# Four-layer graph network: two graph convolutions, gated message passing, grouped graph convolution

A Trainium2 kernel in raw Bass, and a series of changes to it. Each change is traced through the code, then its result is given.

Stage A normalises and convolves four graphs a step through two layers and leaves the result in `x2`; its first eight steps run alone, and the later ones are cut into five pieces that ride along with stage B. Stage B sends four streams through `L` gated message-passing layers, one item per slot, each engine working at fixed lags in `slot_b`. Stage C applies the grouped graph convolution over node slots, after `m2` and `n2` are zeroed and refilled by DMA. The tensor engine multiplies into PSUM banks, ACT evacuates and applies functions, DVE and the pool handle statistics and elementwise work, and SP issues loads. Counted semaphores order the engines, including an engine against its own earlier writes.

## The inputs

The reference program's inputs, by name, type and shape:

~~~text
x: float32 [128, 128, 128]
adj: float32 [128, 128, 128]
nodemask: float32 [128, 128]
L0_gnn_W: float32 [128, 128]
L0_gnn_bias: float32 [128]
L0_gnn_prelu_a: float32 []
L1_gnn_weight: float32 [128, 128]
L1_gnn_bias: float32 [128]
L2_gnn_weight: float32 [5, 128, 128]
L2_gnn_w_ih: float32 [384, 128]
L2_gnn_w_hh: float32 [384, 128]
L2_gnn_b_ih: float32 [384]
L2_gnn_b_hh: float32 [384]
L3_gnn_W1: float32 [5, 128, 256]
L3_gnn_b1: float32 [5, 256]
L3_gnn_W2: float32 [5, 256, 128]
L3_gnn_b2: float32 [5, 128]
L3_gnn_fusion_w: float32 [5]
~~~

## The kernel

This version passes the check below. Parts that the changes do not touch are left out, as marked.

~~~python
from contextlib import ExitStack
import concourse.bass as bass
from concourse import mybir
ALU = mybir.AluOpType
ACT = mybir.ActivationFunctionType
F32 = mybir.dt.float32
BF16 = mybir.dt.bfloat16
F16 = mybir.dt.float16
AX_X = mybir.AxisListType.X
P = 128
EPS = 1e-5
RUNS = [[(0, 25)], [(0, 9)], [(0, 1), (9, 6)], [(6, 3), (12, 3)], [(3, 3), (9, 3)]]
SIZES = [sum(n for _, n in runs) for runs in RUNS]
OFFS = [sum(SIZES[:g]) for g in range(len(SIZES))]
SLOTS = sum(SIZES)
NODES = SIZES[0]
NG = len(RUNS)
SQ = [n * n for n in SIZES]
SQ_OFFS = [sum(SQ[:g]) for g in range(NG)]
def graph_stack_kernel(nc, x, adj, nodemask, w0, bias0, prelu_a, w1, bias1, gw, w_ih, w_hh,
                       b_ih, b_hh, l3_w1, l3_b1, l3_w2, l3_b2, fusion_w, out):
    B, N, D = x.shape
    L = gw.shape[0]
    G4 = 4
    STEPS_A = B // G4
    STREAMS = 4
    ROUNDS = B // (STREAMS * G4)
    GROUPS = B // G4
    ITEMS = GROUPS * L
    TURN = STREAMS * L
    EARLY, LAST_LAG = 13, 22
    ALONE, PIECES = 8, 5
    SLOTS_A = PIECES * (STEPS_A + 4 - ALONE)
    assert SLOTS_A == (ROUNDS - 1) * TURN
    REST = 6
    GC = 16
    STEPS_C = B // GC
    PAIRS = GC // 2
    QUADS = GC // G4
    QN = G4 * NODES
    ROWS_LO = 32
    ADDED = SLOTS - NODES
    GATE = 3 * D
    HC = l3_w1.shape[2] // P
    CS = GC * SLOTS
    SMALL = 6 + NG + NG * HC
    assert N == P and D == P
    an_dram = nc.dram_tensor("an_dram", (B, sum(SQ)), F32, kind="Internal").ap()
# ... lines 49 to 52 left out
    with ctx:
        def sem(name):
            return ctx.enter_context(nc.semaphore(name))
        def sb(name, shape, dt=F32, scope=ctx):
            return scope.enter_context(nc.sbuf_tensor(name, shape, dt))
# ... lines 58 to 72 left out
        eps = sb("eps", [P, GC])
        minus = sb("minus", [P, GC])
        twice_s = sb("twice_s", [P, 1])
        twice_b = sb("twice_b", [P, 1])
# ... lines 77 to 83 left out
        psum = ctx.enter_context(nc.psum_tensor("psum", [P, 8 * 512], F32))
# ... lines 85 to 87 left out
        ADJR = [sb(f"adjr{p}", [P, G4 * N]) for p in range(2)]
        shared = sb("shared", [P, SHARED])
        used = [0]
        def part(shape, dt=F32):
            w = shape[1] * (2 if dt == F16 else 4) // 4
            used[0] += w
            assert used[0] <= SHARED
            return shared[0:shape[0], used[0] - w:used[0]].bitcast(dt)
        HXP = [part([P, 2 * G4 * D], F16) for p in range(2)]
        HTP = [part([P, 2 * G4 * N], F16) for p in range(2)]
        A16 = [part([P, G4 * N], F16) for s in range(STREAMS)]
        HT = [part([P, G4 * N]) for s in range(STREAMS)]
        PT_HI = [part([P, G4 * N], F16) for p in range(2)]
        PT_LO = [part([P, G4 * N], F16) for p in range(2)]
        RT_AT = used[0]
        RT = [part([P, G4 * N]) for p in range(2)]
        ZW = [part([P, G4 * N]) for p in range(2)]
        ZH = [part([P, G4 * N]) for p in range(2)]
        HNP = [part([P, 2 * G4 * D], F16) for p in range(2)]
        HT_HI, HT_LO = [t[:, 0:G4 * N] for t in HTP], [t[:, G4 * N:2 * G4 * N] for t in HTP]
        FTP = [part([P, 2 * G4 * N], F16) for p in range(2)]
        FNP = [part([P, 2 * G4 * D], F16) for p in range(2)] + HXP
        X_OF = [HXP[0], HXP[1], HNP[0], HNP[1]]
        prep0 = RT_AT
        used[0] = 0
        XQ = [part([P, QUADS * D]) for i in range(2)]
        SP_T = part([P, CS])
        STQ = part([P, QUADS * 6])
        MVQ = part([P, QUADS * 2])
        VEQ = part([P, QUADS])
        RSQ = part([P, QUADS])
        OT = part([P, GC * NODES])
        OA = part([P, GC * ADDED])
        HID = [part([P, CS]) for c in range(HC)]
        TT = part([P, CS])
        TN = part([P, PAIRS * P])
# ... lines 124 to 127 left out
        def pieces(t, at=0):
            at = [at]
            def piece(width, rows=P):
                at[0] += width
                return t[0:rows, at[0] - width:at[0]]
            return piece
# ... lines 134 to 148 left out
        adj25 = prep(NODES * NODES)
        deg, deg0, dinv = prep(SLOTS), prep(SLOTS), prep(SLOTS)
        cmp_a = v2[:, 0:sum(SQ)]
        tile = pieces(m2)
        ADJ = [tile(G4 * N) for i in range(4)]
        X0 = [tile(G4 * D) for i in range(4)]
        YT0 = tile(G4 * N)
        WS0 = [tile(G4 * D) for i in range(2)]
        tile = pieces(n2)
        ADJT = [tile(G4 * N) for i in range(4)]
        X1 = [tile(G4 * D) for i in range(4)]
        YT1 = tile(G4 * N)
        WS1 = [tile(G4 * D) for i in range(2)]
        bias_kn = [tile(G4 * D // 2).bitcast(BF16)[0:BIAS_K, :] for i in range(2)]
        ones_k = tile(P // 2).bitcast(BF16)[0:BIAS_K, :]
        tile = pieces(X3[1])
        ST0, ST1 = tile(G4 * 6), tile(G4 * 6)
        MV0, MV1 = [tile(G4 * 2) for i in range(2)], [tile(G4 * 2) for i in range(2)]
        NM1 = [tile(G4) for i in range(2)]
        VE0, VE1 = tile(G4), tile(G4)
        RS0, RS1 = [tile(G4) for i in range(2)], [tile(G4) for i in range(2)]
        assert QUADS * D == G4 * D and N == D
        YB = [sb(f"yb{s}", [P, G4 * D]) for s in range(STREAMS)]
        STB = [sb(f"stb{s}", [P, G4 * 6]) for s in range(STREAMS)]
        MVB = [sb(f"mvb{s}", [P, G4 * 2]) for s in range(STREAMS)]
        VEB = [sb(f"veb{s}", [P, G4]) for s in range(STREAMS)]
        RSB = [sb(f"rsb{s}", [P, G4]) for s in range(STREAMS)]
        NMB = [sb(f"nmb{s}", [P, G4]) for s in range(STREAMS)]
        w_ld_tr = sem("w_ld_tr")
        w_ld_raw = sem("w_ld_raw")
        w_ld_a25 = sem("w_ld_a25")
        w_ld_fw = sem("w_ld_fw")
        w_ld_w0, w_ld_w1 = sem("w_ld_w0"), sem("w_ld_w1")
        w_ld_bias = sem("w_ld_bias")
        w_ld_v = sem("w_ld_v")
        w_bias_hi = sem("w_bias_hi")
        w_bias = sem("w_bias")
# ... lines 186 to 194 left out
        w_v = sem("w_v")
        w_exp = sem("w_exp")
        l3_v = sem("l3_v")
        l3_pow = sem("l3_pow")
        an_st = sem("an_st")
        m2_zero = sem("m2_zero")
        n2_zero = sem("n2_zero")
        l3_ld = sem("l3_ld")
        a_ld = [sem(f"a_ld{i}") for i in range(4)]
        a_tadj = sem("a_tadj")
        a_adjT = sem("a_adjT")
        a_y0, a_yT0, a_z0 = sem("a_y0"), sem("a_yT0"), sem("a_z0")
        a_y1, a_yT1, a_z1 = sem("a_y1"), sem("a_yT1"), sem("a_z1")
        a_up, a_xu, a_w0 = sem("a_up"), sem("a_xu"), sem("a_w0")
        a_w1 = sem("a_w1")
        a_bs0, a_mv0, a_ve0, a_rs0 = sem("a_bs0"), sem("a_mv0"), sem("a_ve0"), sem("a_rs0")
        a_bs1, a_mv1, a_ve1, a_rs1 = sem("a_bs1"), sem("a_mv1"), sem("a_ve1"), sem("a_rs1")
        a_nmn, a_nm1 = sem("a_nmn"), sem("a_nm1")
        a_x1, a_x2 = sem("a_x1"), sem("a_x2")
        b_lda = [sem(f"b_lda{p}") for p in range(2)]
        b_tr = [sem(f"b_tr{p}") for p in range(2)]
        b_a16, b_sxh, b_sxl, b_h0 = sem("b_a16"), sem("b_sxh"), sem("b_sxl"), sem("b_h0")
        b_hth, b_htl = sem("b_hth"), sem("b_htl")
        b_at, b_ph, b_pl = sem("b_at"), sem("b_ph"), sem("b_pl")
        b_R, b_hn, b_I, b_Z = sem("b_R"), sem("b_hn"), sem("b_I"), sem("b_Z")
        b_r, b_z, b_t1, b_t2, b_n = sem("b_r"), sem("b_z"), sem("b_t1"), sem("b_t2"), sem("b_n")
        b_zh, b_q, b_h = sem("b_zh"), sem("b_q"), sem("b_h")
        b_fh, b_fl, b_ye, b_ym, b_y = sem("b_fh"), sem("b_fl"), sem("b_ye"), sem("b_ym"), sem("b_y")
        b_tf = [sem(f"b_tf{p}") for p in range(2)]
        b_bs, b_mv, b_ve, b_rs, b_nm = sem("b_bs"), sem("b_mv"), sem("b_ve"), sem("b_rs"), sem("b_nm")
        b_nmn, b_x3, b_x3h = sem("b_nmn"), sem("b_x3"), sem("b_x3h")
        c_ldx = [sem(f"c_ldx{i}") for i in range(4)]
        c_s, c_st = sem("c_s"), sem("c_st")
        c_h = [sem(f"c_h{c}") for c in range(HC)]
        c_rh = [sem(f"c_rh{c}") for c in range(HC)]
        c_t, c_tt, c_tts, c_n, c_tn = sem("c_t"), sem("c_tt"), sem("c_tts"), sem("c_n"), sem("c_tn")
        c_o, c_ro, c_add, c_f = sem("c_o"), sem("c_ro"), sem("c_add"), sem("c_f")
# ... lines 232 to 236 left out
        def run_a(eng, role, after):
            for k in range(ALONE):
                role(k, k % 4, lambda lag: 0 <= k - lag < STEPS_A)
                after(k)
        def piece_of(t):
            if not 0 <= t < SLOTS_A:
                return None
            k = ALONE + t // PIECES
            return t % PIECES, k, k % 4, lambda lag: 0 <= k - lag < STEPS_A
        def item(j, it):
            at = it + j // TURN
            if isinstance(at, int) and not 0 <= at < ROUNDS:
                return None
            return j % TURN // STREAMS, j % STREAMS, at
        def run_b(slot):
            def body(it, slots):
                for j in slots:
                    slot(lambda lag: item(j - lag, it), it * TURN + j)
# ... lines 255 to 258 left out
        def nth(x):
            l, s, it = x
            return it * TURN + (l * STREAMS + s + 1)
        def gth(x):
            l, s, it = x
            return it * STREAMS + (s + 1)
        def late(x):
            l, s, it = x
            return it * (TURN - STREAMS) + ((l - 1) * STREAMS + s + 1)
        def turned(x):
            l, s, it = x
            return it * (16 * TURN // 2) + 16 * (l * STREAMS // 2 + s // 2 + 1)
        def turned_last(x):
            l, s, it = x
            return it * (16 * STREAMS // 2) + 16 * (s // 2 + 1)
        def reach(eng, signal, value):
            if not (isinstance(value, int) and value <= 0):
                eng.wait_ge(signal, value)
        def halves(t):
            w = G4 * D
            return t[:, 0:w], t[:, w:2 * w]
        def of_group(t, x):
            l, s, it = x
            return t[:, bass.ds(it * (STREAMS * G4 * D) + s * G4 * D, G4 * D)]
        def a_bank(part, k):
            return bank[5] if part == 1 else bank[7] if part == 0 and k == ALONE else bank[4]
        N_B, I_B, P_B, R_B, Z_B, C_B = bank[0], bank[1], bank[2], bank[3], bank[6], bank[7]
        def run_c(step, slot=None):
            def rest(k):
                first = TURN + 4 + k * REST
                for j in range(first, min(first + REST, TURN + LAST_LAG)):
                    slot(lambda lag: item(j - lag, ROUNDS - 1), (ROUNDS - 1) * TURN + j)
            for k in range(STEPS_C + 2):
                has = lambda lag: 0 <= k - lag < STEPS_C
                if slot is None:
                    step(k, has)
                else:
                    step(k, has, rest)
        def wait_apart(eng, signal, value):
            eng.wait_ge(w_ident, 2)
            eng.wait_ge(signal, value)
        def slots(t, g):
            return t.rearrange("p (s c) -> p s c", c=SLOTS)[:, :, OFFS[g]:OFFS[g] + SIZES[g]]
        def slots2(lo, g):
            two = psum[:, lo * 512:(lo + 2) * 512].rearrange("p (b x) -> p b x", b=2)[:, :, 0:GC // 2 * SLOTS]
            return two.rearrange("p b (s c) -> p b s c", c=SLOTS)[:, :, :, OFFS[g]:OFFS[g] + SIZES[g]]
        def by_group(lo, g):
            second = 0 < g < NG - 1
            c = GC * (OFFS[g] - NODES) if second else GC * NODES if g else 0
            return bank[lo + second][:, c:c + GC * SIZES[g]]
        def grp(t, g):
            return t[:, GC * OFFS[g]:GC * (OFFS[g] + SIZES[g])]
        def per_graph(ap, g):
            return ap.rearrange("p (s n) -> p s n", n=SIZES[g])
        def cols(t, i):
            return t[:, i * P:(i + 1) * P]
        def v4(t):
            return t.rearrange("p (s d) -> p s d", s=G4)
        @block.sync
        def _(sp):
            def load_a(k):
                if k >= 4:
                    sp.wait_ge(a_xu, k - 3)
                m = k % 4
                sp.dma_start(v4(ADJ[m][:, :]), adj_nm[:, k * G4:(k + 1) * G4, :]).then_inc(a_ld[m], 16)
                sp.dma_start(v4(X0[m][:, :]), x_nm[:, k * G4:(k + 1) * G4, :]).then_inc(a_ld[m], 16)
# ... lines 325 to 345 left out
            def load_b(s, it):
                q = it * STREAMS + s
                sp.dma_start(v4(ADJR[s % 2][:, :]), adj_nm[:, bass.ds(q * G4, G4), :]).then_inc(b_lda[s % 2], 16)
# ... lines 349 to 374 left out
            def load_blocks(t):
                if t == AN_AT:
                    sp.wait_ge(l3_v, L3_AN)
                    sp.dma_start(an_dram, anT[:, :]).then_inc(an_st, 16)
                if t == M2_LOAD:
                    sp.wait_ge(an_st, 16)
                    sp.wait_ge(m2_zero, ZERO_PARTS)
                if t == N2_LOAD:
                    sp.wait_ge(n2_zero, ZERO_PARTS)
                if M2_LOAD <= t:
                    for dst, src in in_m2[(t - M2_LOAD) * M2_PER:(t - M2_LOAD + 1) * M2_PER]:
                        sp.dma_start(dst, src).then_inc(l3_ld, 16)
                if N2_LOAD <= t:
                    for dst, src in in_n2[(t - N2_LOAD) * N2_PER:(t - N2_LOAD + 1) * N2_PER]:
                        sp.dma_start(dst, src).then_inc(l3_ld, 16)
            def blocks(t):
                return t[:, :].rearrange("p (g c) -> p g c", c=P)
# ... lines 392 to 394 left out
            def load_v(i):
                g = i // 2
                if i == 0:
                    sp.wait_ge(l3_v, L3_AN)
                if i % 2 == 0:
                    sp.dma_start(v1[:, g * HC * P:(g + 1) * HC * P], l3_w1[g]).then_inc(w_ld_v, 16)
                else:
                    sp.dma_start(v2[:, g * HC * P:(g + 1) * HC * P].rearrange("p (c d) -> p c d", c=HC),
                                 l3_w2[g].rearrange("(c p) d -> p c d", p=P)).then_inc(w_ld_v, 16)
            def load_c(k, some=range(G4)):
                sp.wait_ge(b_x3, (k + 1) * GC // G4)
                sp.wait_ge(b_x3h, (k + 1) * GC // G4)
                xv = x2[0:NODES, k * GC * D:(k + 1) * GC * D].rearrange("p (q t d) -> p q t d", t=G4, d=D)
                for t in some:
                    sp.dma_start(X3Q[k % 4][t * NODES:(t + 1) * NODES, :].rearrange("p (q d) -> p q d", d=D),
                                 xv[:, :, t, :]).then_inc(c_ldx[k % 4], 16)
# ... lines 411 to 462 left out
            def store_q(k):
                sp.wait_ge(c_yq, k + 1)
                for t in range(G4):
                    sp.dma_start(out_nm[0:NODES, k * GC + t:(k + 1) * GC:G4, :],
                                 XQ[k % 2][t * NODES:(t + 1) * NODES, :].rearrange("p (q d) -> p q d", d=D))\
                      .then_inc(c_outq[k % 2], 16)
# ... lines 469 to 481 left out
        def _(pool):
# ... lines 483 to 487 left out
            nc.gpsimd.memset(eps[:, :], EPS).then_inc(w_consts, 1)
            nc.gpsimd.memset(minus[:, :], -1.0).then_inc(w_consts, 1)
            nc.gpsimd.memset(ones_row[:, :], 1.0).then_inc(w_consts, 1)
            nc.gpsimd.memset(ones_k, 1.0 / BIAS_ROWS).then_inc(w_consts, 1)
# ... lines 492 to 494 left out
            nc.gpsimd.memset(twice_s[0:NODES, :], 1.0).then_inc(w_twice, 1)
            nc.gpsimd.memset(twice_b[0:NODES, :], EPS).then_inc(w_twice, 1)
            def rstd(mv, ve, rs, n, s_mv, at, s_ve, s_rs):
                pool.wait_ge(s_mv, at)
                nc.gpsimd.tensor_tensor(ve[:, :], mv.rearrange("p (s t) -> p s t", t=2)[:, :, 1],
                                        eps[:, 0:n], ALU.add).then_inc(s_ve, 1)
                pool.wait_ge(s_ve, at)
                nc.gpsimd.tensor_tensor(rs, ve[:, :], half[:, 0:n], ALU.pow).then_inc(s_rs, 1)
            def second_scale(k, p):
                rstd(MV1[p][:, :], VE1, RS1[p][:, :], G4, a_mv1, k - 3, a_ve1, a_rs1)
                nc.gpsimd.tensor_tensor(NM1[p][:, :], MV1[p][:, 0:2 * G4:2], minus[:, 0:G4], ALU.mult)\
                  .then_inc(a_nmn, 1)
                pool.wait_ge(a_rs1, k - 3)
                pool.wait_ge(a_nmn, k - 3)
                nc.gpsimd.tensor_tensor(NM1[p][:, :], NM1[p][:, :], RS1[p][:, :], ALU.mult)\
                  .then_inc(a_nm1, 1)
            def first_scale(k, p):
                rstd(MV0[p][:, :], VE0, RS0[p][:, :], G4, a_mv0, k - 1, a_ve0, a_rs0)
            def apply_x1(k, m, p):
                pool.wait_ge(a_rs0, k - 1)
                for i in range(G4):
                    last = nc.gpsimd.tensor_scalar(cols(X1[(m - 2) % 4], i), cols(WS0[p], i),
                                                   MV0[p][:, 2 * i:2 * i + 1], RS0[p][:, i:i + 1],
                                                   ALU.subtract, ALU.mult)
                last.then_inc(a_x1, 1)
            def step_a(k, m, has):
                p = m % 2
                if has(2):
                    first_scale(k, p)
                    apply_x1(k, m, p)
                if has(4):
                    second_scale(k, p)
            run_a(pool, step_a, lambda k: None)
            def piece_a(part, k, m, has):
                p = m % 2
                if part == 0 and has(4):
                    second_scale(k, p)
                if part == 1 and has(2):
                    first_scale(k, p)
                if part == 2 and has(2):
                    apply_x1(k, m, p)
            def degrees(t):
                i = t // PIECES * 2 + t % PIECES - 3 - 2 * POW_AT
                if t % PIECES >= 3 and 0 <= i < L3_POWS:
                    if i == 0:
                        pool.wait_ge(l3_v, L3_DEG)
                    c0, c1 = i * 4, min(i * 4 + 4, SLOTS)
                    nc.gpsimd.tensor_tensor(dinv[:, c0:c1], deg[:, c0:c1], half[:, 0:c1 - c0], ALU.pow)\
                      .then_inc(l3_pow, 1)
            def zeros(t):
                w = B * SLOTS // ZERO_PARTS
                if 0 <= t - ZERO_M2 < ZERO_POOL:
                    part = t - ZERO_M2
                    if part == 0:
                        pool.wait_ge(a_x1, STEPS_A)
                    nc.gpsimd.memset(m2[:, part * w:(part + 1) * w], 0.0).then_inc(m2_zero, 1)
                if 0 <= t - ZERO_N2 < ZERO_POOL:
                    part = t - ZERO_N2
                    if part == 0:
                        pool.wait_ge(a_x2, STEPS_A)
                    nc.gpsimd.memset(n2[:, part * w:(part + 1) * w], 0.0).then_inc(n2_zero, 1)
            def slot_b(at, t):
# ... lines 557 to 608 left out
                if x and x[0] == L - 1:
# ... lines 610 to 619 left out
                    pool.wait_ge(b_nmn, gth(x))
                    nc.gpsimd.tensor_tensor(NMB[s][:, :], NMB[s][:, :], minus[:, 0:G4], ALU.mult).then_inc(b_nm, 1)
            run_b(slot_b)
            def step_c(k, has, rest):
# ... lines 624 to 633 left out
        def _(act):
            def step_a(k, m, has):
# ... lines 636 to 649 left out
                if has(5):
                    wait_apart(act, a_nm1, k - 4)
                    p = (m - 5) % 2
                    for i in range(G4):
                        last = nc.scalar.activation(x2[:, bass.ds(((k - 5) * G4 + i) * D, D)],
                                                    cols(WS1[p], i), ACT.Identity,
                                                    bias=NM1[p][:, i:i + 1], scale=RS1[p][:, i:i + 1])
                    last.then_inc(a_x2, 1)
            def first_x():
                act.wait_ge(a_x2, 2)
                for s in range(2):
                    nc.scalar.activation(halves(X_OF[s])[0], of_group(x2, (0, s, 0)), ACT.Copy, scale=UP_H)\
                      .then_inc(b_sxh, 1)
            def message_weights(some):
                for l in some:
                    act.wait_ge(w_prod, l + 1)
                    nc.scalar.activation(wx_hi[:, l * GATE:(l + 1) * GATE], bank[5 + l % 3][:, 0:GATE], ACT.Copy)\
                      .then_inc(w_hi, 1)
            def weights(k):
                if k == 1:
                    act.wait_ge(w_tr, 1)
                    nc.scalar.activation(maskT[:, :], bank[5][:, 0:P], ACT.Copy, scale=1.0 / UP_H).then_inc(w_ev, 1)
                    nc.scalar.activation(smallT[:, :], bank[5][:, 2 * P:2 * P + SMALL], ACT.Copy).then_inc(w_ev, 1)
                    act.wait_ge(w_v, W_FMX)
                    nc.scalar.activation(fw[:, :], fw[:, :], ACT.Exp, bias=fmx[:, 0:1], accum_out=fsum[:, 0:1])\
                      .then_inc(w_exp, 1)
                if k == 3:
# ... lines 677 to 680 left out
                    nc.scalar.activation(wh_hi[:, :], bank[7][:, 0:3 * P], ACT.Copy).then_inc(w_hi, 1)
                if k == 4:
                    message_weights((0, 1))
                if k == 5:
                    message_weights((2, 3))
                if k == 6:
                    message_weights((4,))
                    first_x()
            run_a(act, step_a, weights)
            def apply_x2(g, some):
                p = g % 2
                wait_apart(act, a_nm1, g + 1)
                for i in some:
                    last = nc.scalar.activation(x2[:, (g * G4 + i) * D:(g * G4 + i + 1) * D], cols(WS1[p], i),
                                                ACT.Identity, bias=NM1[p][:, i:i + 1], scale=RS1[p][:, i:i + 1])
                if G4 - 1 in some:
                    last.then_inc(a_x2, 1)
            apply_x2(ALONE - 5, range(G4))
            def piece_a(part, k, m, has):
                if part == 0 and has(3):
                    act.wait_ge(a_y1, k - 2)
                    nc.scalar.activation(YT1[:, :], a_bank(0, k)[:, :], ACT.Copy).then_inc(a_yT1, 1)
                if part == 2 and has(1):
                    act.wait_ge(a_xu, k)
                    nc.scalar.activation(a_bank(1, k)[:, :], a_bank(1, k)[:, :], ACT.Relu).then_inc(a_up, 1)
                if part == 3 and has(0):
                    act.wait_ge(a_tadj, k + 1)
                    act.wait_ge(a_y1, k - 3)
                    nc.scalar.activation(ADJT[m][:, :], a_bank(3, k)[:, :], ACT.Copy).then_inc(a_adjT, 1)
                if part == 4 and has(0):
                    act.wait_ge(a_y0, k + 1)
                    nc.scalar.activation(YT0[:, :], a_bank(4, k)[:, :], ACT.Copy).then_inc(a_yT0, 1)
            def zeros(t):
                w = B * SLOTS // ZERO_PARTS
                if 1 <= t - ZERO_M2 <= ZERO_PARTS - ZERO_POOL:
                    part = ZERO_POOL + t - ZERO_M2 - 1
                    act.wait_ge(m2_zero, 1)
                    nc.scalar.activation(m2[:, part * w:(part + 1) * w], m2[:, 0:w], ACT.Copy).then_inc(m2_zero, 1)
                if 1 <= t - ZERO_N2 <= ZERO_PARTS - ZERO_POOL:
                    part = ZERO_POOL + t - ZERO_N2 - 1
                    act.wait_ge(n2_zero, 1)
                    nc.scalar.activation(n2[:, part * w:(part + 1) * w], n2[:, 0:w], ACT.Copy).then_inc(n2_zero, 1)
            def support_out(k):
                act.wait_ge(c_s, k + 1)
                nc.scalar.activation(SP_T[:, :].rearrange("p (b x) -> p b x", b=2),
                                     psum[:, 2 * 512:4 * 512].rearrange("p (b x) -> p b x", b=2)[:, :, 0:CS // 2],
                                     ACT.Copy).then_inc(c_st, 1)
            def slot_b(at, t):
                x = at(2)
                if x:
# ... lines 731 to 733 left out
                    reach(act, b_Z, n - 2)
                    nc.scalar.activation(PT_HI[s % 2][:, :], P_B, ACT.Copy, scale=UP_P / UP_H).then_inc(b_ph, 1)
                x = at(3)
                if x:
# ... lines 738 to 740 left out
                    reach(act, b_h, n - 1)
                    nc.scalar.activation(C_B, RT[s % 2][:, :], ACT.Tanh, bias=nbn[:, 0:1], scale=nunscale[:, 0:1])\
                      .then_inc(b_n, 1)
                x = at(0)
# ... lines 745 to 754 left out
                if x and x[0] == L - 1:
                    l, s, it = x
                    if gth(x) == GROUPS - 1:
                        support_out(0)
                    act.wait_ge(b_h, nth(x))
                    reach(act, b_tf[s % 2], turned_last(x) - 16)
                    nc.scalar.activation(halves(FTP[s % 2])[0], HT[s][:, :], ACT.Copy).then_inc(b_fh, 1)
                a = piece_of(t)
                if a:
                    piece_a(*a)
                zeros(t)
                x = at(2)
                if x:
                    l, s, it = x
                    n = nth(x)
                    act.wait_ge(b_R, n)
                    nc.scalar.activation(RT[s % 2][:, :], R_B, ACT.Sigmoid,
                                         bias=brz[:, 0:1], scale=unscale[:, 0:1]).then_inc(b_r, 1)
                if a and a[0] in (2, 3) and a[3](4):
                    apply_x2(a[1] - 4, (0, 1) if a[0] == 2 else (2, 3))
                x = at(-12)
                if x and x[0] == 0 and x[1] < 2 and x[2] > 0:
                    l, s, it = x
                    act.wait_ge(a_x2, gth(x))
                    reach(act, b_at, nth(x) - TURN)
                    reach(act, b_ye, gth(x) - 6)
                    nc.scalar.activation(halves(X_OF[s])[0], of_group(x2, x), ACT.Copy, scale=UP_H).then_inc(b_sxh, 1)
                x = at(-1)
                if x and x[0] == 0 and x[1] >= 2:
                    l, s, it = x
                    act.wait_ge(a_x2, gth(x))
                    reach(act, b_at, nth(x) - STREAMS)
                    nc.scalar.activation(halves(X_OF[s])[0], of_group(x2, x), ACT.Copy, scale=UP_H).then_inc(b_sxh, 1)
                x = at(21)
                if x and x[0] == L - 1:
                    l, s, it = x
                    wait_apart(act, b_nm, gth(x))
                    for i in range(G4 // 2):
                        last = nc.scalar.activation(
                            x2[:, bass.ds(it * (STREAMS * G4 * D) + (s * G4 + i) * D, D)], cols(YB[s], i),
                            ACT.Identity, bias=NMB[s][:, i:i + 1], scale=RSB[s][:, i:i + 1])
                    last.then_inc(b_x3h, 1)
                x = at(2)
                if x:
                    l, s, it = x
                    n = nth(x)
                    act.wait_ge(b_Z, n)
                    nc.scalar.activation(ZW[s % 2][:, :], Z_B, ACT.Sigmoid,
                                         bias=brz[:, 1:2], scale=unscale[:, 1:2]).then_inc(b_z, 1)
            act.wait_ge(w_v, W_ALL)
            act.wait_ge(w_sc, W_SCALED + 2)
            run_b(slot_b)
            def step_c(k, has, rest):
# ... lines 808 to 816 left out
                if has(0):
# ... lines 818 to 820 left out
                    for g in range(NG):
                        last = nc.scalar.activation(grp(HID[0], g), by_group(0, g), ACT.Relu,
                                                    bias=b1T[:, g * HC:g * HC + 1])
                    last.then_inc(c_rh[0], 1)
                if has(1):
# ... lines 826 to 828 left out
                    for g in range(NG):
                        c = OFFS[g] - NODES
                        nc.scalar.activation(oa[:, :, :, c:c + SIZES[g]] if g else ov, slots2(2, g), ACT.Relu,
                                             bias=nwb2[:, g:g + 1], scale=nw[:, g:g + 1]).then_inc(c_ro, 1)
                if has(0):
                    act.wait_ge(c_t, k + 1)
# ... lines 835 to 839 left out
        def _(dve):
            def norm(tile, st, mv, n, s_in, at, s_bs, s_mv):
                wait_apart(dve, s_in, at)
                for i in range(n):
                    last = nc.vector.bn_stats(st[:, 6 * i:6 * i + 6], tile[:, i * D:(i + 1) * D])
                last.then_inc(s_bs, 1)
                wait_apart(dve, s_bs, at)
                for i in range(n):
                    last = nc.vector.bn_aggr(mv[:, 2 * i:2 * i + 2], st[:, 6 * i:6 * i + 6])
                last.then_inc(s_mv, 1)
            def apply(dst, tile, mv, rs, n, s_rs, at, s_out):
                dve.wait_ge(s_rs, at)
                for i in range(n):
                    last = nc.vector.tensor_scalar(dst(i), tile[:, i * D:(i + 1) * D], mv[:, 2 * i:2 * i + 1],
                                                   rs[:, i:i + 1], ALU.subtract, ALU.mult)
                last.then_inc(s_out, 1)
            scaled = [0]
            def chain(ins):
                scaled[0] += 1
                ins.then_inc(w_sc, 1)
                dve.wait_ge(w_sc, scaled[0])
            def blocks(lo, n):
                return sc_raw[:, lo * P:(lo + n) * P].rearrange("p (g d) -> p g d", g=n)
# ... lines 863 to 869 left out
            def weights_all():
                dve.wait_ge(w_topp, 1)
                chain(nc.vector.tensor_reduce(top_all[:, :], bank[6][0:1, 0:P], AX_X, ALU.max))
                chain(nc.vector.tensor_scalar(w_abs[:, 3:6], w_abs[:, 3:6], UP_P / UP_H, None, ALU.mult))
# ... lines 874 to 894 left out
                def four(t, lo, hi):
                    return t[lo:hi, 0:D].unsqueeze(1).to_broadcast([hi - lo, G4, D])
# ... lines 897 to 911 left out
            def link(ins):
                count[0] += 1
                ins.then_inc(w_v, 1)
                dve.wait_ge(w_v, count[0])
            def fusion_top():
                dve.wait_ge(w_ld_fw, 16)
                link(nc.vector.tensor_reduce(fmx[:, :], fw[:, :], AX_X, ALU.max))
                link(nc.vector.tensor_scalar(fmx[:, :], fmx[:, :], -1.0, None, ALU.mult))
                assert count[0] == W_FMX
            def gate_biases():
# ... lines 922 to 929 left out
                assert count[0] == W_ALL
            def message_weights(some):
                for l in some:
                    dve.wait_ge(w_hi, l + 2)
                    sl = slice(l * GATE, (l + 1) * GATE)
                    nc.vector.tensor_tensor(wx_lo[:, sl], bank[5 + l % 3][:, 0:GATE], wx_hi[:, sl],
                                            ALU.subtract).then_inc(w_lo, 1)
# ... lines 937 to 941 left out
            def scaled_in(g, lo, hi):
                d = dinv[:, OFFS[g]:OFFS[g] + SIZES[g]]
                return nc.vector.tensor_tensor(an[g][:, lo:hi, :], ca[g].rearrange("s i j -> s j i")[:, lo:hi, :],
                                               d.unsqueeze(1).to_broadcast([P, hi - lo, SIZES[g]]), ALU.mult)
# ... lines 946 to 996 left out
            def sloped(k, m, z):
                dve.wait_ge(a_z0, k)
                if k >= 3:
                    dve.wait_ge(a_x1, k - 2)
                nc.vector.scalar_tensor_tensor(WS0[(m - 1) % 2][:, :], z[:, :], alpha[:, 0:1],
                                               X0[(m - 1) % 4][:, :], ALU.mult, ALU.add).then_inc(a_xu, 1)
            def bent(k, m, u):
                dve.wait_ge(a_up, k)
                dve.wait_ge(w_bias, 7)
                nc.vector.scalar_tensor_tensor(WS0[(m - 1) % 2][:, :], u[:, :], rest[:, 0:1],
                                               WS0[(m - 1) % 2][:, :], ALU.mult, ALU.add).then_inc(a_w0, 1)
            def second_sum(k, m, z):
                p = (m - 3) % 2
                dve.wait_ge(a_z1, k - 2)
                if k >= 5:
                    dve.wait_ge(a_x2, k - 4)
                nc.vector.tensor_tensor(WS1[p][:, :], z[:, :], X1[(m - 3) % 4][:, :], ALU.add).then_inc(a_w1, 1)
            def step_a(k, m, has):
                if has(1):
# ... lines 1016 to 1025 left out
            def first_x():
                for s in range(2):
                    hi, lo = halves(X_OF[s])
                    dve.wait_ge(b_sxh, s + 1)
                    nc.vector.scalar_tensor_tensor(lo, of_group(x2, (0, s, 0)), UP_H, hi, ALU.mult, ALU.subtract)\
                      .then_inc(b_sxl, 1)
            def first_adjacency():
                for s in range(2):
                    dve.wait_ge(b_lda[s], 16)
                    nc.vector.tensor_scalar(A16[s][:, :], ADJR[s][:, :], 0.0, None, ALU.not_equal).then_inc(b_a16, 1)
# ... lines 1036 to 1057 left out
            def piece_a(part, k, m, has):
                if part == 0 and has(4) and k > ALONE:
                    p = m % 2
                    norm(WS1[p], ST1, MV1[p], G4, a_w1, k - 3, a_bs1, a_mv1)
                if part == 1 and has(2) and k > ALONE:
                    p = m % 2
                    norm(WS0[p], ST0, MV0[p], G4, a_w0, k - 1, a_bs0, a_mv0)
                if part == 2 and has(1):
                    sloped(k, m, a_bank(1, k))
                if part == 3 and has(3):
                    second_sum(k, m, a_bank(2, k))
                if part == 4 and has(1):
                    bent(k, m, a_bank(1, k))
# ... lines 1071 to 1204 left out
        def _(pe):
            mm = nc.tensor.matmul
            def products(some):
                for l in some:
                    if l == 2:
# ... lines 1210 to 1214 left out
            def weights(k):
# ... lines 1216 to 1245 left out
                if k == 6:
                    products((4,))
            def four(dst, lhs, rhs, signal, bias=None):
                if bias is not None:
                    mm(dst[:, :], ones_k, bias, start=True, stop=False)
                for i in range(G4):
                    last = mm(cols(dst, i), lhs(i), rhs(i), start=bias is None, stop=bias is None or i == G4 - 1)
                last.then_inc(signal, 1)
            def step_a(k, m, has):
# ... lines 1255 to 1266 left out
                if has(3):
                    mp = (m - 3) % 4
                    pe.wait_ge(a_x1, k - 2)
                    four(bank[3], lambda i: cols(X1[mp], i), lambda i: cols(ADJT[mp], i), a_y1)
                if has(0):
# ... lines 1272 to 1281 left out
            def piece_a(part, k, m, has):
                dst = a_bank(part, k)
                if part == 0 and has(3):
                    mp = (m - 3) % 4
                    pe.wait_ge(a_x1, k - 2)
                    if has(1):
                        pe.wait_ge(a_yT0, k)
                    else:
                        pe.wait_ge(a_w1, k - 3)
                    four(dst, lambda i: cols(X1[mp], i), lambda i: cols(ADJT[mp], i), a_y1)
                if part == 1 and has(1):
                    pe.wait_ge(a_yT0, k)
                    pe.wait_ge(a_w0, k - 1)
                    if k == ALONE:
                        pe.wait_ge(w_lo, L)
                    four(dst, lambda i: cols(YT0, i), lambda i: w0_sb[:, :], a_z0, bias_kn[0])
                if part == 2 and has(3):
                    pe.wait_ge(a_yT1, k - 2)
                    if k == ALONE:
                        pe.wait_ge(a_w1, k - 3)
                    four(dst, lambda i: cols(YT1, i), lambda i: w1_sb[:, :], a_z1, bias_kn[1])
                if part == 3 and has(0):
                    pe.wait_ge(a_ld[m], k // 4 * 32 + 32)
                    pe.wait_ge(a_w1, k - 2)
                    for i in range(G4):
                        last = nc.tensor.transpose(cols(dst, i), cols(ADJ[m], i), ident[:, :])
                    last.then_inc(a_tadj, 1)
                if part == 4 and has(0):
                    pe.wait_ge(a_adjT, k + 1)
                    four(dst, lambda i: cols(X0[m], i), lambda i: cols(ADJT[m], i), a_y0)
# ... lines 1312 to 1320 left out
            def hi_passes(dst, w_h, w_l, col, h, start):
                mm(dst, w_h[:, col:col + P], h[:, :], start=start, stop=False)
                mm(dst, w_l[:, col:col + P], h[:, :], start=False, stop=False)
            def lo_pass(dst, w_h, col, lo, stop):
                return mm(dst, w_h[:, col:col + P], lo[:, :], start=False, stop=stop)
            def slot_b(at, t):
                x = at(2)
                if x:
                    l, s, it = x
                    p, n = s % 2, nth(x)
                    if n == 1:
                        pe.wait_ge(w_lo, L + 1)
                        pe.wait_ge(a_w0, ALONE - 1)
                    if l == 0:
                        pe.wait_ge(b_tr[p], turned(x))
                    else:
                        pe.wait_ge(b_hth, late(x))
                    reach(pe, b_r, n - 1)
# ... lines 1339 to 1342 left out
                    if l == 0:
                        pe.wait_ge(b_a16, gth(x))
                        pe.wait_ge(b_sxl, gth(x))
                    else:
                        pe.wait_ge(b_tr[p], turned(x))
                    reach(pe, b_pl, n - 1)
                    for h, half in enumerate(halves(X_OF[s] if l == 0 else HNP[p])):
                        for i in range(G4):
                            last = mm(cols(P_B, i), cols(half, i), cols(A16[s], i), start=h == 0 and i == 0,
                                      stop=h == 1 and i == G4 - 1, skip_group_check=True)
                    last.then_inc(b_at, 1)
# ... lines 1354 to 1393 left out
                def hid(c, lo):
                    for g in range(NG):
                        last = mm(by_group(lo, g), v1[:, (g * HC + c) * P:(g * HC + c + 1) * P],
                                  slots(SP_T[:, :], g), start=True, stop=True)
                    last.then_inc(c_h[c], 1)
# ... lines 1399 to 1428 left out
                            last = mm(by_group(4, g), v2[:, (g * HC + c) * P:(g * HC + c + 1) * P],
                                      grp(HID[c], g), start=c == 0 and g < 2, stop=c == HC - 1 and g >= NG - 2,
                                      skip_group_check=True)
                    last.then_inc(c_t, 1)
            run_c(step_c)
W_FMX, W_ALL = 2, 8
W_TOP, W_SCALED = 4, 14
UP_H, UP_P, W_LIMIT = 64.0, 16.0, 16384.0
ADDS = [(0, 9, 0), (9, 6, 10), (0, 1, 9), (6, 3, 16), (12, 3, 19), (3, 3, 22), (9, 3, 25)]
ADDS_FREE = 2
TT_ON_ACT, TT_ON_DVE = (0, 4), (1, 2, 3)
SHARED = 12288
BIAS_ROWS, BIAS_K = 32, 96
L3_FROM, L3_DEG, L3_AN, L3_POWS = 23, 6, 12, 14
POW_AT = 8
L3_AGAIN = 12
AN_AT = 106
ZERO_PARTS, ZERO_POOL = 8, 4
ZERO_M2, ZERO_N2 = 128, 140
M2_LOAD, M2_PER = 134, 2
N2_LOAD, N2_PER = 146, 1
V_LOAD = 112
L3_LOADS = 4 * sum(len(r) for r in RUNS) + 2 * NG
_INS = ['x', 'adj', 'nodemask', 'L0_gnn_W', 'L0_gnn_bias', 'L0_gnn_prelu_a', 'L1_gnn_weight', 'L1_gnn_bias',
        'L2_gnn_weight', 'L2_gnn_w_ih', 'L2_gnn_w_hh', 'L2_gnn_b_ih', 'L2_gnn_b_hh', 'L3_gnn_W1', 'L3_gnn_b1',
        'L3_gnn_W2', 'L3_gnn_b2', 'L3_gnn_fusion_w']
def kernel(**inputs):
    import numpy as _np
    import concourse.bacc as _bacc
    from concourse import mybir as _mybir
    from concourse.bass_utils import run_bass_kernel_spmd as _run
    nc = _bacc.Bacc("TRN2", target_bir_lowering=False, num_devices=1)
    arrays, args = {}, []
    for name in _INS:
        a = _np.ascontiguousarray(inputs[name])
        if a.ndim == 0:
            a = a.reshape(1)
        arrays[f"in_{name}_dram"] = a
        args.append(nc.dram_tensor(f"in_{name}_dram", a.shape, _mybir.dt.from_np(a.dtype), kind="ExternalInput").ap())
    shape = tuple(inputs['x'].shape)
    args.append(nc.dram_tensor("out_0_dram", shape, _mybir.dt.float32, kind="ExternalOutput").ap())
# ... lines 1470 to 1473 left out
~~~

## The check

Each version is built for the chip and then run in the instruction-level simulator with its race detector on. The run must end, and the outputs must be finite and agree with the reference within bounds. A version can fail by a data race (a PSUM bank conflict among them), a semaphore race, a deadlock, NaN or inf, wrong values, a read of memory that it has not written, or a refusal by the build. The simulator fills memory that was never written with NaN and refuses most reads of bytes that still belong to an earlier tile.

## Change 1, to the kernel above

~~~diff
--- before.py
+++ after.py
@@ -775,7 +775,6 @@
                 x = at(-12)
                 if x and x[0] == 0 and x[1] < 2 and x[2] > 0:
                     l, s, it = x
-                    act.wait_ge(a_x2, gth(x))
                     reach(act, b_at, nth(x) - TURN)
                     reach(act, b_ye, gth(x) - 6)
                     nc.scalar.activation(halves(X_OF[s])[0], of_group(x2, x), ACT.Copy, scale=UP_H).then_inc(b_sxh, 1)
~~~

The change removes ACT's wait on `a_x2` before it copies the `x2` groups of streams 0 and 1 into `X_OF[s]` for every round after the first. Two things are to be checked: whether ACT's `apply_x2` writes to the group have completed before that copy reads them, and whether every later reader released by `b_sxh` also finds the `x2` group finished.

The copy for item `(0, s, it)` falls in slot `20 * (it - 1) + 8 + s`. Its group `4 * it + s` is written by `apply_x2` at step `4 * it + s + 4`, parts 2 and 3. Counted from `20 * (it - 1)`, stream 0 is written in slots 2 and 3 and copied in 8; stream 1 is written in 7 and 8 and copied in 9.

In each of these copies' slots ACT first issues the `PT_HI` copy of the item at lag 2, and later, ahead of the `at(-12)` block, it runs `act.wait_ge(b_R, n)` for that same item. The reset-gate sum in `R_B` takes the item's message, and `PT_HI` is the message's high half, so `b_R` follows that copy. ScalarE's queue is strict FIFO (the Trainium skill, PSUM page), so everything ACT issued in earlier slots, both halves of `apply_x2` included, is complete.

The reading copy itself carries `.then_inc(b_sxh, 1)`, which fires on its completion. A reader of the `x2` group that waits on `b_sxh` therefore stands behind the same finished writes.

Verdict: it passes the check.

Result: the version passed the check.

## Change 2, to the kernel above

~~~diff
--- before.py
+++ after.py
@@ -164,7 +164,7 @@
         tile = pieces(X3[1])
         ST0, ST1 = tile(G4 * 6), tile(G4 * 6)
         MV0, MV1 = [tile(G4 * 2) for i in range(2)], [tile(G4 * 2) for i in range(2)]
-        NM1 = [tile(G4) for i in range(2)]
+        NM0, NM1 = [tile(G4) for i in range(2)], [tile(G4) for i in range(2)]
         VE0, VE1 = tile(G4), tile(G4)
         RS0, RS1 = [tile(G4) for i in range(2)], [tile(G4) for i in range(2)]
         assert QUADS * D == G4 * D and N == D
@@ -210,6 +210,7 @@
         a_bs0, a_mv0, a_ve0, a_rs0 = sem("a_bs0"), sem("a_mv0"), sem("a_ve0"), sem("a_rs0")
         a_bs1, a_mv1, a_ve1, a_rs1 = sem("a_bs1"), sem("a_mv1"), sem("a_ve1"), sem("a_rs1")
         a_nmn, a_nm1 = sem("a_nmn"), sem("a_nm1")
+        a_nmn0, a_nm0 = sem("a_nmn0"), sem("a_nm0")
         a_x1, a_x2 = sem("a_x1"), sem("a_x2")
         b_lda = [sem(f"b_lda{p}") for p in range(2)]
         b_tr = [sem(f"b_tr{p}") for p in range(2)]
@@ -510,6 +511,13 @@
                   .then_inc(a_nm1, 1)
             def first_scale(k, p):
                 rstd(MV0[p][:, :], VE0, RS0[p][:, :], G4, a_mv0, k - 1, a_ve0, a_rs0)
+                if k >= ALONE:
+                    nc.gpsimd.tensor_tensor(NM0[p][:, :], MV0[p][:, 0:2 * G4:2], minus[:, 0:G4], ALU.mult)\
+                      .then_inc(a_nmn0, 1)
+                    pool.wait_ge(a_rs0, k - 1)
+                    pool.wait_ge(a_nmn0, k - ALONE + 1)
+                    nc.gpsimd.tensor_tensor(NM0[p][:, :], NM0[p][:, :], RS0[p][:, :], ALU.mult)\
+                      .then_inc(a_nm0, 1)
             def apply_x1(k, m, p):
                 pool.wait_ge(a_rs0, k - 1)
                 for i in range(G4):
@@ -531,8 +539,6 @@
                     second_scale(k, p)
                 if part == 1 and has(2):
                     first_scale(k, p)
-                if part == 2 and has(2):
-                    apply_x1(k, m, p)
             def degrees(t):
                 i = t // PIECES * 2 + t % PIECES - 3 - 2 * POW_AT
                 if t % PIECES >= 3 and 0 <= i < L3_POWS:
@@ -696,6 +702,14 @@
                 if G4 - 1 in some:
                     last.then_inc(a_x2, 1)
             apply_x2(ALONE - 5, range(G4))
+            def apply_x1(k, some):
+                p = k % 2
+                wait_apart(act, a_nm0, k - ALONE + 1)
+                for i in some:
+                    last = nc.scalar.activation(cols(X1[(k - 2) % 4], i), cols(WS0[p], i), ACT.Identity,
+                                                bias=NM0[p][:, i:i + 1], scale=RS0[p][:, i:i + 1])
+                if G4 - 1 in some:
+                    last.then_inc(a_x1, 1)
             def piece_a(part, k, m, has):
                 if part == 0 and has(3):
                     act.wait_ge(a_y1, k - 2)
@@ -770,8 +784,10 @@
                     act.wait_ge(b_R, n)
                     nc.scalar.activation(RT[s % 2][:, :], R_B, ACT.Sigmoid,
                                          bias=brz[:, 0:1], scale=unscale[:, 0:1]).then_inc(b_r, 1)
-                if a and a[0] in (2, 3) and a[3](4):
-                    apply_x2(a[1] - 4, (0, 1) if a[0] == 2 else (2, 3))
+                if a and a[0] in (1, 2) and a[3](4):
+                    apply_x2(a[1] - 4, (0, 1) if a[0] == 1 else (2, 3))
+                if a and a[0] in (3, 4) and a[3](2):
+                    apply_x1(a[1], (0, 1) if a[0] == 3 else (2, 3))
                 x = at(-12)
                 if x and x[0] == 0 and x[1] < 2 and x[2] > 0:
                     l, s, it = x
@@ -1444,8 +1460,8 @@
 L3_AGAIN = 12
 AN_AT = 106
 ZERO_PARTS, ZERO_POOL = 8, 4
-ZERO_M2, ZERO_N2 = 128, 140
-M2_LOAD, M2_PER = 134, 2
+ZERO_M2, ZERO_N2 = 131, 140
+M2_LOAD, M2_PER = 137, 2
 N2_LOAD, N2_PER = 146, 1
 V_LOAD = 112
 L3_LOADS = 4 * sum(len(r) for r in RUNS) + 2 * NG
~~~

The change moves the piecewise `apply_x1` from the pool engine to ACT, with `NM0` as its bias, runs `apply_x2` one piece earlier, and shifts `ZERO_M2` and `M2_LOAD` by three. Two things are to be checked: whether `a_nm0` orders ACT's reads of `WS0`, `RS0` and `NM0` against their writers, and whether ACT's last `a_x1` increment precedes its own wait on `m2_zero`.

At part 1 the pool's `rstd` waits `a_mv0` for `k - 1`. DVE's `norm` gives that after `a_w0` reaches `k - 1`, so tile `k - 2` of `WS0` is complete. The pool then waits `a_rs0` and `a_nmn0` before the product that raises `a_nm0` to `k - ALONE + 1`, the value ACT awaits. All three inputs are written. For reuse, `sloped` at step `k + 1` waits `a_x1` for `k - 1`, which is the count ACT's step `k` leaves: six from `run_a`, the seventh at step 8. `bent`, `norm` and the pool's rewriting of `RS0[p]` and `NM0[p]` follow it. The former readers of the `X1` tile are done too: DVE's `second_sum` of step `k - 3` stands ahead of the `norm` behind `a_nm0`, and ACT has waited `a_y1` for `k - 2` in part 0, past PE's product of step `k - 3`.

`scaled_in` lays the graphs over `P` partitions, so `B` is 128 and `STEPS_A` 32. The last step with `has(2)` is 33, whose parts 3 and 4 are slots 128 and 129; there `a_x1` reaches 32. The pool's `pool.wait_ge(a_x1, STEPS_A)` stands at slot 131, and ACT's `act.wait_ge(m2_zero, 1)` in slots 132 to 135. No `a_x1` increment is queued behind that wait, so no circle forms.

Verdict: it passes the check.

Result: the version passed the check.

## Change 3, on top of change 2

~~~diff
--- before.py
+++ after.py
@@ -798,7 +798,6 @@
                 x = at(-1)
                 if x and x[0] == 0 and x[1] >= 2:
                     l, s, it = x
-                    act.wait_ge(a_x2, gth(x))
                     reach(act, b_at, nth(x) - STREAMS)
                     nc.scalar.activation(halves(X_OF[s])[0], of_group(x2, x), ACT.Copy, scale=UP_H).then_inc(b_sxh, 1)
                 x = at(21)
~~~

The change removes ACT's wait on `a_x2` before it copies the `x2` groups of streams 2 and 3 into `X_OF[s]`. Two things are to be checked: whether the `apply_x2` writes to those groups have completed before the copies read them, in every round including the first, and whether readers released by `b_sxh` find those groups finished.

The `at(-1)` copies of round `it` fall in slots `20 * it + 1` and `20 * it + 2`. In round 0, group 2 is the third `a_x2` increment, from step 7. In slot 1, ahead of the copy, ACT runs `apply_x2(4, (0, 1))`, which waits `a_nm1` for 5. The fifth `a_nm1` follows the fifth `a_mv1` and so the fifth `second_sum`, which at `k` = 7 waited `a_x2` for 3. Group 2 is complete.

Group 3 comes from `apply_x2(ALONE - 5, range(G4))`, ahead of slot 0. In slot 2 ACT issues the first `PT_HI` copy behind it and then waits `b_R` for 1; the reset-gate sum takes that message, so `b_R` follows the copy. ScalarE's queue is strict FIFO (the Trainium skill, PSUM page), so group 3 is complete. In later rounds the groups end in slots `20 * it - 8` and `20 * it - 3`, and the same `b_R` wait stands in each copy's slot.

Each copy carries `.then_inc(b_sxh, 1)`, so a reader waiting on `b_sxh` comes after the finished group.

Verdict: it passes the check.

Result: the version passed the check.
